# A change to a kernel

A Trainium2 kernel in raw Bass. Each change is traced through the code before it is run; then its result is given, and at the end why.

## The inputs

From the reference program:

~~~python
kernel_name = 'mk_conv_attn_hybrid_d2_conv_nchw128_r4_524494'
~~~

The reference program's inputs, by name, type and shape:

~~~text
x: float32 [8, 32, 16, 16]
L0_conv_w_off: float32 [18, 32, 3, 3]
L0_conv_b_off: float32 [18]
L0_conv_w_dcn: float32 [32, 32, 3, 3]
L1_attn_v_matrix: float32 [4, 8, 1, 32, 32]
L1_attn_q_matrix: float32 [4, 8, 1, 32, 32]
L1_ffn_gate_w: float32 [16, 32]
L1_ffn_gate_b: float32 [16]
L1_ffn_weight1: float32 [16, 33, 128]
L1_ffn_weight2: float32 [16, 129, 32]
~~~

## The kernel

This version passes the check below. Parts that the changes do not touch are left out, as marked.

~~~python
from contextlib import ExitStack
import numpy as np
import concourse.bass as bass
from concourse import mybir
F32 = mybir.dt.float32
ACT = mybir.ActivationFunctionType
ALU = mybir.AluOpType
AX = mybir.AxisListType
B, C, H, W = 8, 32, 16, 16
T = H * W
TAPS, KS = 9, 3
LAYERS, HEADS = 4, 8
E, HID, TOPK = 16, 128, 8
EPS = 1e-5
P = 128
GB = P // C
G = B // GB
PAIRS = GB // 2
BR = 4
BLOCKS = H // BR
BP = BR * W
UNITS = PAIRS * BLOCKS
WR = P // W
DENSE_ROWS = (0, WR)
LOCAL_ROWS = tuple(min(max(BR * j - 2, 0), H - WR) for j in range(BLOCKS))
NW = len(LOCAL_ROWS)
OC = 2 * TAPS
HATS = {"local": 4, "dense": 2}
RING = 3
# ... lines 30 to 54 left out
FIRST = ("identity", "pick_offsets")
def build(nc, ap):
# ... lines 57 to 59 left out
    with ExitStack() as ctx:
        def sb(name, shape):
            return ctx.enter_context(nc.sbuf_tensor(name, shape, F32))
        def sem(name):
            return ctx.enter_context(nc.semaphore(name))
        table = sb("table", [P, all_w])
        at = {}
# ... lines 67 to 70 left out
        ident = at["identity"]
        same_image3 = at["same_image"].rearrange("p (b c) -> p b c", b=GB)
# ... lines 73 to 79 left out
        gate_w = sb("gate_w", [P, G, P])
        gate_c = sb("gate_c", [P, G, P])
# ... lines 82 to 98 left out
        is_far = ctx.enter_context(nc.sbuf_tensor("is_far", [1, 1], mybir.dt.int32))
        hat_y = sb("hat_y", [P, G, UNITS * TAPS * H])
        hat_x = sb("hat_x", [P, G, UNITS * TAPS * W])
        hats = sb("hats", [P, 2 * TAPS * T])
        wts = sb("wts", [P, 2, BLOCKS * TAPS * 2 * P])
        samp = sb("samp", [P, 2, 2, T])
        samp8 = sb("samp8", [P, T])
# ... lines 106 to 108 left out
        ln_r = sb("ln_r", [P, 2, G, GB])
        ln_rep = sb("ln_rep", [P, 2, E, G, GB])
        z_t = [[sb(f"z_t{n}_{g}", [P, 2, P]) for g in range(G)] for n in range(2)]
        z = [sb(f"z{g}", [P, T]) for g in range(G)]
        gram = [sb(f"gram{g}", [P, P]) for g in range(G)]
        qg = [sb(f"qg{g}", [P, HEADS * C]) for g in range(G)]
        step = [sb(f"step{g}", [P, P]) for g in range(G)]
        step_c = [sb(f"step_c{g}", [P, P]) for g in range(G)]
        ga = [sb(f"ga{g}", [P, P]) for g in range(G)]
        x2 = [sb(f"x2_{g}", [P, T]) for g in range(G)]
        raw = sb("raw", [P, T])
        logit = sb("logit", [P, T])
        logit_r = sb("logit_r", [P, T])
        top = sb("top", [P, TOPK])
        neg_max = sb("neg_max", [P, 2])
# ... lines 124 to 127 left out
        route_t = sb("route_t", [P, 2, P])
        pool_d = sb("pool_d", [P, GB, G * E])
        pool_e = sb("pool_e", [P, E, B])
        hid_d = sb("hid_d", [P, 4, 4 * 5 * B])
        ex_d = sb("ex_d", [P, B, C])
        y = [sb(f"y{g}", [P, T]) for g in range(G)]
        bank = [ctx.enter_context(nc.psum_tensor(f"bank{i}", [P, 512], F32)) for i in range(8)]
        ring = bank[:RING]
        smp_ps = [bank[3], bank[4]]
        s8_ps = bank[5]
        conv_ps = bank[6]
        tok_ps = [bank[7], bank[6]]
        ch_ps = [bank[3], bank[2]]
        chain_ps = [bank[0], bank[1]]
        raw_ps = bank[0]
        scale_ps = bank[1]
        route_ps = [bank[1], bank[5]]
        pool_ps = bank[4]
        y_ps = [bank[3], bank[2]]
        warm_ps = bank[7]
        s = {n: sem(n) for n in (
            "x0_in", "x1_in", "tab0_in", "tab1_in", "woff_in", "wk_in", "qv_in", "ffn_in",
            "warm_set", "hid_set", "eps_set", "pad_set", "gn_var", "gn_std", "pad_done", "gn_done", "off_mm", "off_done", "gnt_mm",
            "gnt_done", "offt_mm", "offt_done", "dist_x", "abs_x", "hat_x", "dist_y", "abs_y", "hat_y", "near_n",
            "near_mm", "near_done", "prod", "tr_bank", "evac", "smp_mm", "smp0_done", "smp1_done",
            "s8_done", "conv_mm", "co_mm", "x1_done",
            "gate_mm", "gate_done", "raw_mm", "raw_done", "recip_done", "scale_rep", "scale_mm", "logit_done", "top_done", "prob_done", "route_done", "rt_mm", "rt_done",
            "pl_mm", "pl_done", "sp_mm", "sp_done", "hid_mm", "hid_done", "ex_mm", "ex_done",
            "y_mm", "y_done", "y1_done", "out_done", "vector_op", "act_table")}
        for n in ("ln_mm", "ln_sq", "ln_var", "ln_std", "zt_done", "z_tr", "z_done", "gram_mm", "gram_done",
                  "qg_mm", "qg_done", "step_mm", "step_done", "comp_done", "ga_mm", "ga_done",
                  "move_mm", "move_done", "next_mm", "att_mm", "x2_done"):
            s[n] = [sem(f"{n}{g}") for g in range(G)]
        block = ctx.enter_context(nc.Block())
        def windows(mode, j):
            return (j,) if mode == "local" else (0, NW - 1)
        def hats_of(mode, u):
            size = TAPS * P * len(windows(mode, 0))
            at_u = u % HATS[mode] * size
            return hats[:, at_u:at_u + size]
        def banks(mode, n, j):
            nw = len(windows(mode, 0))
            return n * TAPS * nw * BLOCKS // 4 + -(-TAPS * nw * (j + 1) // 4)
        PN = G * PAIRS
        U = PN * BLOCKS
        @block.sync
        def _(sp):
# ... lines 175 to 182 left out
            sp.dma_start(v_t[:], ap["v_t"]).then_inc(s["qv_in"], 16)
            sp.dma_start(gate_w[:], ap["gate_w"]).then_inc(s["ffn_in"], 16)
            sp.dma_start(gate_b[:], ap["gate_b"]).then_inc(s["ffn_in"], 16)
            sp.dma_start(w1[:], ap["w1"]).then_inc(s["ffn_in"], 16)
# ... lines 187 to 192 left out
        FFN_IN = 16 * 6
        PARTS = ((0, (0,)), (0, (1,)), (1, (0, 1)))
        def part_of(buf, k):
            g, pairs = PARTS[k]
            size = BLOCKS * TAPS * W
            return buf[:, g, pairs[0] * size:(pairs[-1] + 1) * size]
        def distance_x(eng, k):
            g, pairs = PARTS[k]
            n = len(pairs) * BLOCKS
            o = off_t[:, g, pairs[0] * BLOCKS * TAPS:(pairs[-1] + 1) * BLOCKS * TAPS, 1]
            eng.tensor_tensor(
                part_of(hat_x, k).rearrange("p (u n) -> p u n", u=n).rearrange("p u (k q) -> p u k q", k=TAPS),
                at["dx_base"].rearrange("p (k q) -> p k q", k=TAPS).unsqueeze(1).broadcast_to([P, n, TAPS, W]),
                o.rearrange("p (u k) -> p u k", k=TAPS).unsqueeze(3).broadcast_to([P, n, TAPS, W]),
                ALU.add).then_inc(s["dist_x"], 1)
        def distance_y(eng, k):
            g, pairs = PARTS[k]
            n = len(pairs)
            o = off_t[:, g, pairs[0] * BLOCKS * TAPS:(pairs[-1] + 1) * BLOCKS * TAPS, 0]
            eng.tensor_tensor(
                part_of(hat_y, k).rearrange("p (r n) -> p r n", r=n).rearrange("p r (u q) -> p r u q", q=H),
                at["dy_base"].rearrange("p (u q) -> p u q", q=H).unsqueeze(1).broadcast_to([P, n, BLOCKS * TAPS, H]),
                o.rearrange("p (r u) -> p r u", r=n).unsqueeze(3).broadcast_to([P, n, BLOCKS * TAPS, H]),
                ALU.add).then_inc(s["dist_y"], 1)
# ... lines 217 to 231 left out
        def _(dve):
            count = [0]
            def link(ins):
                count[0] += 1
                ins.then_inc(s["vector_op"], 1)
                dve.wait_ge(s["vector_op"], count[0])
            def issue(ins):
                count[0] += 1
                ins.then_inc(s["vector_op"], 1)
                return count[0]
            def group_norm(g):
                dve.wait_ge(s["x0_in"] if g == 0 else s["x1_in"], 16)
                link(dve.bn_stats(gn_stats[:, g, :], x_in[g][:]))
                r = gn_r
                dve.bn_aggr(gn_mv[:, g, :], gn_stats[:, g, :]).then_inc(s["gn_var"], 1)
                dve.wait_ge(s["gn_std"], g + 1)
                link(dve.reciprocal(r[:, g, 4:5], r[:, g, 1:2]))
                dve.wait_ge(s["pad_set"], g + 1)
                dve.tensor_scalar(gn_pad[g][:, 1:H + 1, 1:W + 1], x_in[g][:].rearrange("p (h w) -> p h w", h=H),
                                  gn_mv[:, g, 0:1], r[:, g, 4:5], ALU.subtract, ALU.mult).then_inc(s["pad_done"], 1)
            def largest(g):
                dve.wait_ge(s["off_done"], g + 1)
                link(dve.tensor_reduce(near_max[:, g:g + 1], off[g][:], AX.X, ALU.max, apply_absolute_value=True))
            def count_near():
                dve.tensor_scalar(near_max[:], near_max[:], 1.0, 0.0, ALU.is_le, ALU.add,
                                  accum_out=near_n[:]).then_inc(s["near_n"], 1)
            def decide():
                dve.wait_ge(s["near_mm"], 1)
                dve.tensor_scalar(is_far[:], bank[6][0:1, 0:1], float(G * GB * TAPS), None,
                                  ALU.is_lt).then_inc(s["near_done"], 1)
            def hat(buf, k, absd, done):
                dve.wait_ge(s[absd], k + 1)
                d = part_of(buf, k)
                dve.tensor_scalar(d, d, 1.0, 1.0, ALU.min, ALU.subtract).then_inc(s[done], 1)
            def product(mode, u):
                nr, g, v = WR if mode == "local" else H, u // UNITS, u % UNITS
                if u in (0, BLOCKS, UNITS):
                    part = (0, BLOCKS, UNITS).index(u)
                    dve.wait_ge(s["hat_x"], part + 1)
                    dve.wait_ge(s["hat_y"], part + 1)
                old = u - HATS[mode]
                if old >= 0:
                    dve.wait_ge(s["tr_bank"], banks(mode, old // BLOCKS, old % BLOCKS))
                r0 = LOCAL_ROWS[v % BLOCKS] if mode == "local" else 0
                hy = hat_y[:, g, v * TAPS * H:(v + 1) * TAPS * H].rearrange("p (k q) -> p k q", k=TAPS)[:, :, r0:r0 + nr]
                hx = hat_x[:, g, v * TAPS * W:(v + 1) * TAPS * W].rearrange("p (k q) -> p k q", k=TAPS)
                out = hats_of(mode, u).rearrange("p (k m) -> p k m", k=TAPS).rearrange("p k (r q) -> p k r q", q=W)
                for taps in ((slice(0, 4), slice(4, TAPS)) if u == 0 else (slice(0, TAPS),)):
                    n = taps.stop - taps.start
                    dve.tensor_tensor(out[:, taps], hy[:, taps].unsqueeze(3).broadcast_to([P, n, nr, W]),
                                      hx[:, taps].unsqueeze(2).broadcast_to([P, n, nr, W]),
                                      ALU.mult).then_inc(s["prod"], 1)
            def sampled(n):
                dve.wait_ge(s["smp_mm"], n + 1)
                if n >= 1:
                    dve.wait_ge(s["conv_mm"], n)
                dve.tensor_copy(samp[:, 0].rearrange("p k t -> p (k t)"), smp_ps[0][:]).then_inc(s["smp0_done"], 1)
            def x1_sum(g):
                dve.wait_ge(s["co_mm"], g + 1)
                dve.tensor_tensor(x1[g][:], conv_ps[:, 0:T], x_in[g][:], ALU.add).then_inc(s["x1_done"], 1)
            def convolve(mode):
                for u in range(U):
                    product(mode, u)
                    n, j = divmod(u, BLOCKS)
                    if j == 2 and n >= 1:
                        sampled(n - 1)
                    if u == 2:
                        hat(hat_x, 1, "abs_x", "hat_x")
                    if u == 3:
                        hat(hat_y, 1, "abs_y", "hat_y")
                    if u == BLOCKS + 1:
                        hat(hat_x, 2, "abs_x", "hat_x")
                    if u == BLOCKS + 3:
                        hat(hat_y, 2, "abs_y", "hat_y")
                    if u == UNITS + 3:
                        x1_sum(0)
                    if u == UNITS + 6:
                        ln_variance(0, 0)
                    if u == UNITS + 7:
                        ln_scale(0)
                gram_copy(0)
                sampled(PN - 1)
                x1_sum(G - 1)
            seg = lambda a: a.rearrange("p (s c) -> p s c", c=C)
            def ln_variance(n, g):
                st = lambda k: ln_s[:, n, k, g, :]
                dve.wait_ge(s["ln_sq"][g], n + 1)
                dve.tensor_reduce(st(1), seg(ln_sq[g][:]), AX.X, ALU.add).then_inc(s["ln_var"][g], 1)
            def ln_scale(g):
                st = lambda k: ln_s[:, 0, k, g, :]
                dve.wait_ge(s["ln_std"][g], 1)
                link(dve.reciprocal(st(6), st(3)))
                dve.tensor_tensor(seg(z_t[0][g][:].rearrange("p h q -> p (h q)")), seg(tok_ps[g][:, 0:T]),
                                  st(6).unsqueeze(2).broadcast_to([P, 2 * GB, C]), ALU.mult).then_inc(s["zt_done"][g], 1)
            def token_scale(g):
                dve.wait_ge(s["ln_std"][g], 2)
                dve.reciprocal(ln_r[:, :, g, :], ln_s[:, 1, 3, g, :].rearrange("p (h b) -> p h b", h=2)).then_inc(s["recip_done"], 1)
                dve.wait_ge(s["recip_done"], g + 1)
                for h in range(2):
                    dve.tensor_copy(ln_rep[:, h, :, g, :], ln_r[:, h, g, :].unsqueeze(1).broadcast_to([P, E, GB])).then_inc(s["scale_rep"], 1)
                dve.tensor_tensor(z_t[1][g][:].rearrange("p h (b c) -> p h b c", b=GB),
                                  tok_ps[g][:, 0:T].rearrange("p (h b c) -> p h b c", h=2, b=GB),
                                  ln_r[:, :, g, :].unsqueeze(3).broadcast_to([P, 2, GB, C]),
                                  ALU.mult).then_inc(s["zt_done"][g], 1)
            def gram_copy(g):
                dve.wait_ge(s["gram_mm"][g], 1)
                dve.tensor_copy(gram[g][:], tok_ps[g][:, 2 * P:3 * P]).then_inc(s["gram_done"][g], 1)
            def chain_step(l, g):
                dve.wait_ge(s["step_mm"][g], l + 1)
                dve.scalar_tensor_tensor(out=step[g][:].rearrange("p (b c) -> p b c", b=GB),
                                         in0=chain_ps[g][:, T:T + C].unsqueeze(1).broadcast_to([P, GB, C]),
                                         scalar=1.0 / (T * HEADS), in1=same_image3, op0=ALU.mult,
                                         op1=ALU.mult).then_inc(s["step_done"][g], 1)
                if l < LAYERS - 1:
                    dve.tensor_scalar(step_c[g][:].rearrange("p (b c) -> p b c", b=GB),
                                      chain_ps[g][:, T:T + C].unsqueeze(1).broadcast_to([P, GB, C]),
                                      1.0 / (T * HEADS), None, ALU.mult).then_inc(s["comp_done"][g], 1)
            def chain_gram(l, g):
                dve.wait_ge(s["ga_mm"][g], l + 1)
                dve.tensor_tensor(ga[g][:], chain_ps[g][:, T + C:T + C + P], at["same_image"],
                                  ALU.mult).then_inc(s["ga_done"][g], 1)
            def x2_sum(g):
                dve.wait_ge(s["att_mm"][g], 1)
                dve.tensor_tensor(x2[g][:], ch_ps[g][:, 0:T], x1[g][:], ALU.add).then_inc(s["x2_done"][g], 1)
            def experts():
                dve.wait_ge(s["scale_mm"], 1)
                dve.wait_ge(s["raw_done"], 1)
                dve.tensor_tensor(logit[:], scale_ps[:, 0:T], raw[:], ALU.mult).then_inc(s["logit_done"], 1)
                dve.wait_ge(s["logit_done"], 1)
                dve.max(top[:], logit[:]).then_inc(s["top_done"], 1)
                dve.wait_ge(s["top_done"], 1)
                link(dve.tensor_scalar(neg_max[:, 0:1], top[:, 0:1], gate_b[:, 0:1], -1.0, ALU.add, ALU.mult))
                dve.tensor_scalar(neg_max[:, 1:2], neg_max[:, 0:1], gate_b[:, 0:1], None, ALU.add).then_inc(s["top_done"], 1)
                link(dve.match_replace(logit_r[:], top[:], logit[:], -3.0e38))
                issue(dve.tensor_tensor(chosen[:], logit[:], logit_r[:], ALU.not_equal))
                dve.wait_ge(s["prob_done"], 1)
                link(dve.reciprocal(prob_s[:, 1:2], prob_s[:, 0:1]))
                for h in range(2):
                    q = slice(h * P, (h + 1) * P)
                    dve.scalar_tensor_tensor(out=route[:, q], in0=prob[:, q], scalar=prob_s[:, 1:2], in1=chosen[:, q],
                                             op0=ALU.mult, op1=ALU.mult).then_inc(s["route_done"], 1)
                dve.wait_ge(s["pl_mm"], 1)
                dve.tensor_tensor(pool_d[:], pool_ps[:, 0:G * E].unsqueeze(1).broadcast_to([P, GB, G * E]), same_image3,
                                  ALU.mult).then_inc(s["pl_done"], 1)
                dve.wait_ge(s["sp_mm"], 1)
                dve.tensor_tensor(pool_e[:].rearrange("p e (g b) -> p g e b", g=G),
                                  bank[5][:, 0:P].rearrange("p (b g e) -> p g e b", b=GB, g=G),
                                  at["quarter_expert"].unsqueeze(1).unsqueeze(3).broadcast_to([P, G, E, GB]),
                                  ALU.mult).then_inc(s["sp_done"], 1)
                dve.wait_ge(s["ex_mm"], 1)
                for g in range(G):
                    b = slice(g * GB, (g + 1) * GB)
                    dve.tensor_tensor(ex_d[:, b], bank[7][:, 0:C].unsqueeze(1).broadcast_to([P, GB, C]),
                                      at["own_image"][:, b].unsqueeze(2).broadcast_to([P, GB, C]),
                                      ALU.mult).then_inc(s["ex_done"], 1)
                dve.wait_ge(s["y_mm"], 1)
                dve.tensor_copy(y[0][:], y_ps[0][:, 0:T]).then_inc(s["y_done"], 1)
# ... lines 389 to 405 left out
            with dve.If(far_flag):
                convolve("dense")
            count[0] = links
            with dve.Else():
                convolve("local")
            chain_step(0, 0)
            ln_variance(0, 1)
            chain_gram(0, 0)
            ln_scale(1)
            gram_copy(1)
            for l in range(1, LAYERS):
                chain_step(l, 0)
                if l < LAYERS - 1:
                    chain_gram(l, 0)
                chain_step(l - 1, 1)
                chain_gram(l - 1, 1)
            x2_sum(0)
            ln_variance(1, 0)
            chain_step(LAYERS - 1, 1)
            token_scale(0)
            x2_sum(1)
            ln_variance(1, 1)
            token_scale(1)
# ... lines 429 to 431 left out
        def _(act):
# ... lines 433 to 435 left out
            def group_norm(g):
                act.wait_ge(s["gn_var"], g + 1)
                act.activation(gn_r[:, g, 1:2], gn_mv[:, g, 1:2], ACT.Sqrt, bias=eps[:, 0:1]).then_inc(s["gn_std"], 1)
            def contiguous(g):
                act.wait_ge(s["pad_done"], g + 1)
                act.copy(gn[g][:].rearrange("p (h w) -> p h w", h=H),
                         gn_pad[g][:, 1:H + 1, 1:W + 1]).then_inc(s["gn_done"], 1)
            def offsets(g):
                act.wait_ge(s["off_mm"], g + 1)
                if g == 0:
                    act.wait_ge(s["woff_in"], 32)
                act.activation(off[g][:], bank[g][0:GB * OC, 0:T], ACT.Identity,
                               bias=b_off[0:GB * OC, 0:1]).then_inc(s["off_done"], 1)
            def windows_t(g):
                act.wait_ge(s["gnt_mm"], g + 1)
                act.copy(gn_t[g][:].rearrange("p w q -> p (w q)"), bank[2 + g][:]).then_inc(s["gnt_done"], 1)
            def magnitude(buf, k, dist, absd):
                act.wait_ge(s[dist], k + 1)
                d = part_of(buf, k)
                act.activation(d, d, ACT.Abs).then_inc(s[absd], 1)
            def sampled(n):
                act.wait_ge(s["smp_mm"], n + 1)
                if n >= 1:
                    act.wait_ge(s["conv_mm"], n)
                act.copy(samp[:, 1].rearrange("p k t -> p (k t)"), smp_ps[1][:]).then_inc(s["smp1_done"], 1)
                g, pr = divmod(n, PAIRS)
                if pr == PAIRS - 1:
                    if g:
                        act.wait_ge(s["co_mm"], g)
                    act.copy(samp8[:], s8_ps[:, 0:T]).then_inc(s["s8_done"], 1)
            def convolve(mode):
                nw = len(windows(mode, 0))
                per = TAPS * BLOCKS * nw // 4
                for n in range(PN):
                    if n >= 2:
                        act.wait_ge(s["smp_mm"], n - 1)
                    for i in range(per):
                        if n >= 1 and i == 2 * TAPS * nw // 4:
                            sampled(n - 1)
                        if n == PN - 1 and i == TAPS * nw // 4:
                            ln_square(0, 0)
                        if n == PN - 1 and i == 3 * TAPS * nw // 4:
                            ln_root(0, 0)
                        if n == 0 and i == 3 * TAPS * nw // 4:
                            magnitude(hat_x, 2, "dist_x", "abs_x")
                        if n == 1 and i == 2 * TAPS * nw // 4:
                            magnitude(hat_y, 2, "dist_y", "abs_y")
                        f = n * per + i
                        act.wait_ge(s["tr_bank"], f + 1)
                        act.copy(wts[:, n % 2, 512 * i:512 * i + 512], ring[f % RING][:]).then_inc(s["evac"], 1)
                sampled(PN - 1)
            def ln_square(n, g):
                act.wait_ge(s["ln_mm"][g], n + 1)
                act.activation(ln_sq[g][:], tok_ps[g][:, 0:T], ACT.Square).then_inc(s["ln_sq"][g], 1)
            def ln_root(n, g):
                act.wait_ge(s["ln_var"][g], n + 1)
                act.activation(ln_s[:, n, 3, g, :], ln_s[:, n, 1, g, :], ACT.Sqrt, bias=eps[:, 0:1],
                               scale=1.0 / C).then_inc(s["ln_std"][g], 1)
            def z_copy(g):
                act.wait_ge(s["z_tr"][g], 1)
                act.copy(z[g][:], ch_ps[g][:, 0:T]).then_inc(s["z_done"][g], 1)
            def chain_heads(l, g):
                act.wait_ge(s["qg_mm"][g], l + 1)
                act.copy(qg[g][:], chain_ps[g][:, 0:T]).then_inc(s["qg_done"][g], 1)
            def chain_next(l, g):
                act.wait_ge(s["next_mm"][g], l + 1)
                act.copy(gram[g][:], chain_ps[g][:, T + C:T + C + P]).then_inc(s["gram_done"][g], 1)
            def chain_move(l, g):
                act.wait_ge(s["move_mm"][g], l + 1)
                act.copy(z[g][:], ch_ps[g][:, 0:T]).then_inc(s["move_done"][g], 1)
            def gate_center():
                act.wait_ge(s["gate_mm"], 1)
                act.copy(gate_c[:].rearrange("p g n -> p (g n)"), bank[4][:, 0:G * P]).then_inc(s["gate_done"], 1)
            for g in range(G):
                group_norm(g)
            for g in range(G):
                contiguous(g)
            offsets(0)
            magnitude(hat_x, 0, "dist_x", "abs_x")
# ... lines 515 to 520 left out
            act.wait_ge(s["offt_mm"], 2)
            act.copy(off_t[:, 1].rearrange("p u a -> p (u a)"), bank[5][:, 0:UNITS * OC]).then_inc(s["offt_done"], 1)
            act.wait_ge(s["near_done"], 1)
            far_flag = act.value_load(is_far[0:1, 0:1], min_val=0, max_val=1)
            with act.If(far_flag):
                convolve("dense")
            with act.Else():
                convolve("local")
            chain_heads(0, 0)
            z_copy(0)
            ln_square(0, 1)
            ln_root(0, 1)
            chain_next(0, 0)
            chain_move(0, 0)
            chain_heads(1, 0)
            chain_heads(0, 1)
            z_copy(1)
            gate_center()
            for l in range(1, LAYERS):
                if l < LAYERS - 1:
                    chain_next(l, 0)
                chain_next(l - 1, 1)
                if l < LAYERS - 1:
                    chain_move(l, 0)
                    chain_heads(l + 1, 0)
                chain_move(l - 1, 1)
                chain_heads(l, 1)
            ln_square(1, 0)
            ln_root(1, 0)
            ln_square(1, 1)
            act.wait_ge(s["raw_mm"], 1)
            act.copy(raw[:], raw_ps[:, 0:T]).then_inc(s["raw_done"], 1)
            ln_root(1, 1)
            act.wait_ge(s["act_table"], 1)
# ... lines 555 to 560 left out
            for h in range(2):
                act.wait_ge(s["rt_mm"], h + 1)
                act.copy(route_t[:, h, :], route_ps[h][:, 0:P]).then_inc(s["rt_done"], 1)
            act.wait_ge(s["hid_mm"], 1)
            act.wait_ge(s["hid_set"], 1)
            act.activation(hid_d[:].rearrange("p q (e n) -> p q e n", e=4)[:, :, :, 0:B],
                           bank[6][:, 0:P].rearrange("p (q e n) -> p q e n", q=4, e=4), ACT.Gelu).then_inc(s["hid_done"], 1)
            act.wait_ge(s["y_mm"], 2)
            act.copy(y[1][:], y_ps[1][:, 0:T]).then_inc(s["y1_done"], 1)
            act.wait_ge(s["y1_done"], 1)
            act.dma_start(ap["out"][1], y[1][:]).then_inc(s["out_done"], 16)
        @block.tensor
        def _(pe):
            def keep_busy(n):
                pe.wait_ge(s["warm_set"], 1)
                for _ in range(n):
                    pe.matmul(warm_ps[:, 0:T], warm[:, 0:P], warm[:], start=True, stop=True)
            def fill(n, out):
                for _ in range(n):
                    pe.matmul(out[:, 0:P], warm[:, 0:P], warm[:, 0:P], start=True, stop=True)
            def offsets(g, taps):
                pe.wait_ge(s["pad_done"], g + 1)
                if g == 0:
                    pe.wait_ge(s["woff_in"], 32)
                for t in taps:
                    dy, dx = divmod(t, KS)
                    mm = pe.matmul(bank[g][0:GB * OC, 0:T], w_off[:, t, :], gn_pad[g][:, dy:dy + H, dx:dx + W],
                                   start=(t == 0), stop=(t == TAPS - 1))
                if t == TAPS - 1:
                    mm.then_inc(s["off_mm"], 1)
            def windows_t(g):
                pe.wait_ge(s["gn_done"], g + 1)
                for w, r in enumerate(LOCAL_ROWS):
                    mm = pe.transpose(bank[2 + g][:, w * P:(w + 1) * P], gn[g][:, r * W:(r + WR) * W], ident)
                mm.then_inc(s["gnt_mm"], 1)
            def offsets_t(g):
                pe.wait_ge(s["off_done"], g + 1)
                if g == 0:
                    pe.wait_ge(s["tab0_in"], 16)
                out = bank[4 + g][:, 0:UNITS * OC].rearrange("p (r j c) -> p r j c", r=PAIRS, j=BLOCKS)
                pick = at["pick_offsets"][0:GB * OC].rearrange("p (r i c) -> p r i c", r=PAIRS, i=2)
                for j in range(BLOCKS):
                    for i in range(2):
                        mm = pe.matmul(out[i * BP:(i + 1) * BP, :, j, :], off[g][:, j * BP:(j + 1) * BP],
                                       pick[:, :, i, :], start=True, stop=True)
                mm.then_inc(s["offt_mm"], 1)
            def count_near():
                pe.wait_ge(s["tab1_in"], 16)
                pe.wait_ge(s["near_n"], 1)
                pe.matmul(bank[6][0:1, 0:1], near_n[:], at["row_channels"][0:GB * OC, :], start=True,
                          stop=True).then_inc(s["near_mm"], 1)
            def transposes(mode, u, half):
                n, j = divmod(u, BLOCKS)
                nw = len(windows(mode, 0))
                per = TAPS * BLOCKS * nw // 4
                pe.wait_ge(s["prod"], half + 1 if u == 0 else u + 2)
                for i in (range(4 * nw), range(4 * nw, TAPS * nw))[half]:
                    slot = j * TAPS * nw + i
                    f = n * per + slot // 4
                    if slot % 4 == 0 and f >= RING:
                        pe.wait_ge(s["evac"], f - RING + 1)
                    mm = pe.transpose(ring[f % RING][:, (slot % 4) * P:(slot % 4 + 1) * P],
                                      hats_of(mode, u)[:, i * P:(i + 1) * P], ident)
                    if slot % 4 == 3:
                        mm.then_inc(s["tr_bank"], 1)
            def sample(mode, u, i):
                n, j = divmod(u, BLOCKS)
                g, pr = divmod(n, PAIRS)
                nw = len(windows(mode, 0))
                if j == 0 and n:
                    pe.wait_ge(s[f"smp{i}_done"], n)
                if j == 0 and pr == 0 and g:
                    pe.wait_ge(s["s8_done"], g)
                pe.wait_ge(s["evac"], banks(mode, n, j))
                w = wts[:, n % 2, 0:BLOCKS * TAPS * nw * P].rearrange("q (j k m) -> q j k m", j=BLOCKS, k=TAPS)
                w = w.rearrange("q j k (h i p) -> q j k h i p", h=nw, i=2)
                b = 2 * pr + i
                for h, win in enumerate(windows(mode, j)):
                    lhs = gn_t[g][:, win, b * C:(b + 1) * C]
                    for jj in range(4):
                        pe.matmul(
                            smp_ps[i][jj * C:(jj + 1) * C, :].rearrange("p (k t) -> p k t", k=2)[:, :, j * BP:(j + 1) * BP],
                            lhs, w[:, j, jj:TAPS - 1:4, h, i, :], start=(h == 0), stop=(h == nw - 1),
                            tile_position=(0, jj * C))
                    mm = pe.matmul(s8_ps[b * C:(b + 1) * C, j * BP:(j + 1) * BP], lhs, w[:, j, TAPS - 1, h, i, :],
                                   start=(h == 0), stop=(h == nw - 1), tile_position=(0, b * C))
                if j == BLOCKS - 1 and i == 1:
                    mm.then_inc(s["smp_mm"], 1)
            def contract(n):
# ... lines 650 to 662 left out
                if pr == PAIRS - 1:
                    pe.wait_ge(s["s8_done"], g + 1)
                    pe.matmul(conv_ps[:, 0:T], w_k8[:], samp8[:], start=False, stop=True,
                              skip_group_check=True).then_inc(s["co_mm"], 1)
            def convolve(mode):
                pe.wait_ge(s["gnt_done"], G)
                for u in range(U):
                    transposes(mode, u, 0)
                    transposes(mode, u, 1)
                    if u > BLOCKS and u % BLOCKS == 2:
                        contract(u // BLOCKS - 1)
                    if u >= 2:
                        sample(mode, u - 2, 0)
                        sample(mode, u - 2, 1)
                    if u == UNITS + 3:
                        center(0, 0)
                for u in range(U - 2, U):
                    for i in range(2):
                        sample(mode, u, i)
                    if u == U - 2:
                        gram_start(0)
                pe.wait_ge(s["qv_in"], 32)
                chain_heads(0, 0)
                contract(PN - 1)
            def center(n, g):
                src = (x1, x2)[n]
                if n == 0:
                    pe.wait_ge(s["x1_done"], g + 1)
                else:
                    pe.wait_ge(s["x2_done"][g], 1)
                for h in range(2):
                    mm = pe.matmul(tok_ps[g][:, h * P:(h + 1) * P], src[g][:, h * P:(h + 1) * P], at["center"],
                                   start=True, stop=True)
                mm.then_inc(s["ln_mm"][g], 1)
            def gram_start(g):
                pe.wait_ge(s["zt_done"][g], 1)
                for b in range(GB):
                    q = slice(b * C, (b + 1) * C)
                    for h in range(2):
                        for r in range(4):
                            mm = pe.matmul(tok_ps[g][r * C:(r + 1) * C, 2 * P + b * C:2 * P + (b + 1) * C], z_t[0][g][:, h, q],
                                           z_t[0][g][:, h, q], start=(h == 0), stop=(h == 1), tile_position=(0, r * C),
                                           skip_group_check=True)
                mm.then_inc(s["gram_mm"][g], 1)
            def z_back(g):
                pe.wait_ge(s["zt_done"][g], 1)
                for h in range(2):
                    mm = pe.transpose(ch_ps[g][:, h * P:(h + 1) * P], z_t[0][g][:, h, :], ident)
                mm.then_inc(s["z_tr"][g], 1)
            def chain_heads(l, g):
                pe.wait_ge(s["gram_done"][g], l + 1)
                for b in range(GB):
                    for r in range(4):
                        rows = slice(r * C, (r + 1) * C)
                        mm = pe.matmul(chain_ps[g][rows, b * 2 * C:(b + 1) * 2 * C], gram[g][rows, b * C:(b + 1) * C],
                                       q_t[rows, l, :], start=True, stop=True, tile_position=(r * C, r * C),
                                       skip_group_check=True)
                mm.then_inc(s["qg_mm"][g], 1)
            def chain_part(l, g):
                pe.wait_ge(s["qg_done"][g], l + 1)
                pe.matmul(chain_ps[g][:, T:T + C], ident, at["step_identity"], start=True, stop=False, skip_group_check=True)
                for half in range(2):
                    for b in range(GB):
                        at_b = b * 2 * C + half * C
                        mm = pe.matmul(chain_ps[g][b * C:(b + 1) * C, T:T + C], qg[g][:, at_b:at_b + C], v_t[:, l, half, :],
                                       start=False, stop=(half == 1), tile_position=(0, b * C), skip_group_check=True)
                mm.then_inc(s["step_mm"][g], 1)
            def chain_gram(l, g):
                pe.wait_ge(s["step_done"][g], l + 1)
                if l < LAYERS - 1:
                    pe.wait_ge(s["comp_done"][g], l + 1)
                pe.matmul(chain_ps[g][:, T + C:T + C + P], gram[g][:], step[g][:], start=True,
                          stop=True).then_inc(s["ga_mm"][g], 1)
            def chain_next(l, g):
                pe.wait_ge(s["ga_done"][g], l + 1)
                pe.matmul(chain_ps[g][:, T + C:T + C + P], step_c[g][:], ga[g][:],
                          start=True, stop=True).then_inc(s["next_mm"][g], 1)
            def chain_move(l, g):
                pe.wait_ge(s["step_done"][g], l + 1)
                if l:
                    pe.wait_ge(s["move_done"][g], l)
                else:
                    pe.wait_ge(s["z_done"][g], 1)
                pe.matmul(ch_ps[g][:, 0:T], step[g][:], z[g][:], start=True, stop=True).then_inc(s["move_mm"][g], 1)
            def attend(g):
                pe.wait_ge(s["step_done"][g], LAYERS)
                pe.wait_ge(s["move_done"][g], LAYERS - 1)
                pe.matmul(ch_ps[g][:, 0:T], step[g][:], z[g][:], start=True, stop=True).then_inc(s["att_mm"][g], 1)
            def gate_center():
                pe.wait_ge(s["ffn_in"], FFN_IN)
                for g in range(G):
                    mm = pe.matmul(bank[4][:, g * P:(g + 1) * P], at["center"], gate_w[:, g, :], start=True, stop=True)
                mm.then_inc(s["gate_mm"], 1)
            def gate(g):
                if g == 0:
                    pe.wait_ge(s["gate_done"], 1)
                mm = pe.matmul(raw_ps[:, 0:T], gate_c[:, g, :], x2[g][:], start=(g == 0), stop=(g == G - 1))
                if g == G - 1:
                    mm.then_inc(s["raw_mm"], 1)
            def experts():
                pe.wait_ge(s["scale_rep"], 2 * G)
                for h in range(2):
                    mm = pe.transpose(scale_ps[:, h * P:(h + 1) * P], ln_rep[:, h].rearrange("p e g b -> p (e g b)"), ident)
                mm.then_inc(s["scale_mm"], 1)
                for g in range(G):
                    pe.matmul(y_ps[g][:, 0:T], ident, x2[g][:], start=True, stop=False, skip_group_check=True)
                fill(8, bank[4])
                for h in range(2):
                    pe.wait_ge(s["route_done"], h + 1)
                    pe.transpose(route_ps[h][:, 0:P], route[:, h * P:(h + 1) * P], ident).then_inc(s["rt_mm"], 1)
                pe.matmul(bank[6][:, 0:P], b1[:], at["expert_columns"][0:E, :], start=True, stop=False,
                          skip_group_check=True)
                pe.wait_ge(s["rt_done"], 2)
# ... lines 776 to 803 left out
                for g in range(G):
                    pe.wait_ge(s["ex_done"], g + 1)
                    pe.matmul(y_ps[g][:, 0:T], ex_d[:, g * GB:(g + 1) * GB, :].rearrange("p b o -> p (b o)"), route[:],
                              start=False, stop=True, skip_group_check=True).then_inc(s["y_mm"], 1)
            keep_busy(5)
            offsets(0, range(TAPS))
# ... lines 810 to 820 left out
                convolve("dense")
            with pe.Else():
                convolve("local")
            z_back(0)
            chain_part(0, 0)
            center(0, 1)
            chain_gram(0, 0)
            chain_move(0, 0)
            chain_next(0, 0)
            gram_start(1)
            chain_heads(1, 0)
            chain_heads(0, 1)
            z_back(1)
            chain_part(1, 0)
            gate_center()
            for l in range(1, LAYERS):
                if l < LAYERS - 1:
                    chain_gram(l, 0)
                chain_part(l - 1, 1)
                if l < LAYERS - 1:
                    chain_next(l, 0)
                    chain_move(l, 0)
                else:
                    attend(0)
                chain_gram(l - 1, 1)
                if l < LAYERS - 1:
                    chain_heads(l + 1, 0)
                chain_move(l - 1, 1)
                chain_next(l - 1, 1)
                if l < LAYERS - 1:
                    chain_part(l + 1, 0)
                chain_heads(l, 1)
            center(1, 0)
            chain_part(LAYERS - 1, 1)
            gate(0)
            attend(1)
            center(1, 1)
            gate(1)
            experts()
def kernel(x, L0_conv_w_off, L0_conv_b_off, L0_conv_w_dcn, L1_attn_v_matrix, L1_attn_q_matrix,
           L1_ffn_gate_w, L1_ffn_gate_b, L1_ffn_weight1, L1_ffn_weight2):
# ... lines 862 to 874 left out
    a["b_off"][:GB * OC, 0] = np.tile(np.asarray(L0_conv_b_off), GB)
# ... lines 876 to 897 left out
    ap = {n: nc.dram_tensor("in_" + n, v.shape, F32, kind="ExternalInput").ap() for n, v in a.items()}
    ap["out"] = nc.dram_tensor("out", (G, P, T), F32, kind="ExternalOutput").ap()
# ... lines 900 to 903 left out
~~~

## The check

Each version is built for the chip and then run in the instruction-level simulator with its race detector on. The run must end, and the outputs must be finite and agree with the reference within bounds. A version can fail by a data race, a semaphore race, a deadlock, NaN or inf, wrong values, a read of memory that it has not written, or a refusal by the build. The simulator fills memory that was never written with NaN and refuses most reads of bytes that still belong to an earlier tile.

## Change 1, to the kernel above

~~~diff
--- before.py
+++ after.py
@@ -112,9 +112,8 @@
         z = [sb(f"z{g}", [P, T]) for g in range(G)]
         gram = [sb(f"gram{g}", [P, P]) for g in range(G)]
         qg = [sb(f"qg{g}", [P, HEADS * C]) for g in range(G)]
-        step = [sb(f"step{g}", [P, P]) for g in range(G)]
-        step_c = [sb(f"step_c{g}", [P, P]) for g in range(G)]
-        ga = [sb(f"ga{g}", [P, P]) for g in range(G)]
+        step = [sb(f"step{g}", [P, C]) for g in range(G)]
+        ga = [sb(f"ga{g}", [P, C]) for g in range(G)]
         x2 = [sb(f"x2_{g}", [P, T]) for g in range(G)]
         raw = sb("raw", [P, T])
         logit = sb("logit", [P, T])
@@ -131,14 +130,16 @@
         hid_d = sb("hid_d", [P, 4, 4 * 5 * B])
         ex_d = sb("ex_d", [P, B, C])
         y = [sb(f"y{g}", [P, T]) for g in range(G)]
-        bank = [ctx.enter_context(nc.psum_tensor(f"bank{i}", [P, 512], F32)) for i in range(8)]
+        banks = ctx.enter_context(nc.psum_tensor("banks", [P, 8, 512], F32))
+        bank = [banks[:, i] for i in (3, 7, 2, 1, 4, 5, 6, 0)]
         ring = bank[:RING]
         smp_ps = [bank[3], bank[4]]
         s8_ps = bank[5]
         conv_ps = bank[6]
-        tok_ps = [bank[7], bank[6]]
+        tok_ps = [bank[7], bank[7]]
         ch_ps = [bank[3], bank[2]]
         chain_ps = [bank[0], bank[1]]
+        next_ps = [banks[:, 3 + g:7 + g, 512 - C:512] for g in range(G)]
         raw_ps = bank[0]
         scale_ps = bank[1]
         route_ps = [bank[1], bank[5]]
@@ -155,7 +156,7 @@
             "pl_mm", "pl_done", "sp_mm", "sp_done", "hid_mm", "hid_done", "ex_mm", "ex_done",
             "y_mm", "y_done", "y1_done", "out_done", "vector_op", "act_table")}
         for n in ("ln_mm", "ln_sq", "ln_var", "ln_std", "zt_done", "z_tr", "z_done", "gram_mm", "gram_done",
-                  "qg_mm", "qg_done", "step_mm", "step_done", "comp_done", "ga_mm", "ga_done",
+                  "qg_mm", "qg_done", "step_mm", "step_done", "ga_mm", "ga_done",
                   "move_mm", "move_done", "next_mm", "att_mm", "x2_done"):
             s[n] = [sem(f"{n}{g}") for g in range(G)]
         block = ctx.enter_context(nc.Block())
@@ -165,7 +166,7 @@
             size = TAPS * P * len(windows(mode, 0))
             at_u = u % HATS[mode] * size
             return hats[:, at_u:at_u + size]
-        def banks(mode, n, j):
+        def filled(mode, n, j):
             nw = len(windows(mode, 0))
             return n * TAPS * nw * BLOCKS // 4 + -(-TAPS * nw * (j + 1) // 4)
         PN = G * PAIRS
@@ -271,7 +272,7 @@
                     dve.wait_ge(s["hat_y"], part + 1)
                 old = u - HATS[mode]
                 if old >= 0:
-                    dve.wait_ge(s["tr_bank"], banks(mode, old // BLOCKS, old % BLOCKS))
+                    dve.wait_ge(s["tr_bank"], filled(mode, old // BLOCKS, old % BLOCKS))
                 r0 = LOCAL_ROWS[v % BLOCKS] if mode == "local" else 0
                 hy = hat_y[:, g, v * TAPS * H:(v + 1) * TAPS * H].rearrange("p (k q) -> p k q", k=TAPS)[:, :, r0:r0 + nr]
                 hx = hat_x[:, g, v * TAPS * W:(v + 1) * TAPS * W].rearrange("p (k q) -> p k q", k=TAPS)
@@ -338,18 +339,11 @@
                 dve.tensor_copy(gram[g][:], tok_ps[g][:, 2 * P:3 * P]).then_inc(s["gram_done"][g], 1)
             def chain_step(l, g):
                 dve.wait_ge(s["step_mm"][g], l + 1)
-                dve.scalar_tensor_tensor(out=step[g][:].rearrange("p (b c) -> p b c", b=GB),
-                                         in0=chain_ps[g][:, T:T + C].unsqueeze(1).broadcast_to([P, GB, C]),
-                                         scalar=1.0 / (T * HEADS), in1=same_image3, op0=ALU.mult,
-                                         op1=ALU.mult).then_inc(s["step_done"][g], 1)
-                if l < LAYERS - 1:
-                    dve.tensor_scalar(step_c[g][:].rearrange("p (b c) -> p b c", b=GB),
-                                      chain_ps[g][:, T:T + C].unsqueeze(1).broadcast_to([P, GB, C]),
-                                      1.0 / (T * HEADS), None, ALU.mult).then_inc(s["comp_done"][g], 1)
+                dve.tensor_scalar(step[g][:], chain_ps[g][:, T:T + C], 1.0 / (T * HEADS), None,
+                                  ALU.mult).then_inc(s["step_done"][g], 1)
             def chain_gram(l, g):
                 dve.wait_ge(s["ga_mm"][g], l + 1)
-                dve.tensor_tensor(ga[g][:], chain_ps[g][:, T + C:T + C + P], at["same_image"],
-                                  ALU.mult).then_inc(s["ga_done"][g], 1)
+                dve.tensor_copy(ga[g][:], chain_ps[g][:, T + C:T + 2 * C]).then_inc(s["ga_done"][g], 1)
             def x2_sum(g):
                 dve.wait_ge(s["att_mm"][g], 1)
                 dve.tensor_tensor(x2[g][:], ch_ps[g][:, 0:T], x1[g][:], ALU.add).then_inc(s["x2_done"][g], 1)
@@ -409,17 +403,20 @@
             with dve.Else():
                 convolve("local")
             chain_step(0, 0)
+            chain_gram(0, 0)
             ln_variance(0, 1)
-            chain_gram(0, 0)
             ln_scale(1)
             gram_copy(1)
+            chain_step(1, 0)
             for l in range(1, LAYERS):
-                chain_step(l, 0)
                 if l < LAYERS - 1:
                     chain_gram(l, 0)
+                if l == LAYERS - 1:
+                    x2_sum(0)
                 chain_step(l - 1, 1)
                 chain_gram(l - 1, 1)
-            x2_sum(0)
+                if l < LAYERS - 1:
+                    chain_step(l + 1, 0)
             ln_variance(1, 0)
             chain_step(LAYERS - 1, 1)
             token_scale(0)
@@ -499,13 +496,13 @@
                 act.copy(qg[g][:], chain_ps[g][:, 0:T]).then_inc(s["qg_done"][g], 1)
             def chain_next(l, g):
                 act.wait_ge(s["next_mm"][g], l + 1)
-                act.copy(gram[g][:], chain_ps[g][:, T + C:T + C + P]).then_inc(s["gram_done"][g], 1)
+                act.copy(gram[g][:].rearrange("p (b c) -> p b c", b=GB), next_ps[g]).then_inc(s["gram_done"][g], 1)
             def chain_move(l, g):
                 act.wait_ge(s["move_mm"][g], l + 1)
                 act.copy(z[g][:], ch_ps[g][:, 0:T]).then_inc(s["move_done"][g], 1)
             def gate_center():
                 act.wait_ge(s["gate_mm"], 1)
-                act.copy(gate_c[:].rearrange("p g n -> p (g n)"), bank[4][:, 0:G * P]).then_inc(s["gate_done"], 1)
+                act.copy(gate_c[:].rearrange("p g n -> p (g n)"), tok_ps[0][:, 0:G * P]).then_inc(s["gate_done"], 1)
             for g in range(G):
                 group_norm(g)
             for g in range(G):
@@ -529,23 +526,24 @@
             chain_heads(0, 0)
             z_copy(0)
             ln_square(0, 1)
+            chain_move(0, 0)
             ln_root(0, 1)
             chain_next(0, 0)
-            chain_move(0, 0)
             chain_heads(1, 0)
+            z_copy(1)
             chain_heads(0, 1)
-            z_copy(1)
             gate_center()
             for l in range(1, LAYERS):
                 if l < LAYERS - 1:
+                    chain_move(l, 0)
                     chain_next(l, 0)
+                chain_move(l - 1, 1)
+                if l < LAYERS - 1:
+                    chain_heads(l + 1, 0)
                 chain_next(l - 1, 1)
-                if l < LAYERS - 1:
-                    chain_move(l, 0)
-                    chain_heads(l + 1, 0)
-                chain_move(l - 1, 1)
+                if l == LAYERS - 1:
+                    ln_square(1, 0)
                 chain_heads(l, 1)
-            ln_square(1, 0)
             ln_root(1, 0)
             ln_square(1, 1)
             act.wait_ge(s["raw_mm"], 1)
@@ -631,7 +629,7 @@
                     pe.wait_ge(s[f"smp{i}_done"], n)
                 if j == 0 and pr == 0 and g:
                     pe.wait_ge(s["s8_done"], g)
-                pe.wait_ge(s["evac"], banks(mode, n, j))
+                pe.wait_ge(s["evac"], filled(mode, n, j))
                 w = wts[:, n % 2, 0:BLOCKS * TAPS * nw * P].rearrange("q (j k m) -> q j k m", j=BLOCKS, k=TAPS)
                 w = w.rearrange("q j k (h i p) -> q j k h i p", h=nw, i=2)
                 b = 2 * pr + i
@@ -690,6 +688,10 @@
                     pe.wait_ge(s["x1_done"], g + 1)
                 else:
                     pe.wait_ge(s["x2_done"][g], 1)
+                    if g:
+                        pe.wait_ge(s["zt_done"][0], 2)
+                    else:
+                        pe.wait_ge(s["gate_done"], 1)
                 for h in range(2):
                     mm = pe.matmul(tok_ps[g][:, h * P:(h + 1) * P], src[g][:, h * P:(h + 1) * P], at["center"],
                                    start=True, stop=True)
@@ -719,8 +721,11 @@
                                        skip_group_check=True)
                 mm.then_inc(s["qg_mm"][g], 1)
             def chain_part(l, g):
+                for b in range(GB):
+                    rows = slice(b * C, (b + 1) * C)
+                    pe.matmul(chain_ps[g][rows, T:T + C], ident[rows, rows], at["step_identity"][rows, :], start=True, stop=False,
+                              tile_position=(b * C, b * C), skip_group_check=True)
                 pe.wait_ge(s["qg_done"][g], l + 1)
-                pe.matmul(chain_ps[g][:, T:T + C], ident, at["step_identity"], start=True, stop=False, skip_group_check=True)
                 for half in range(2):
                     for b in range(GB):
                         at_b = b * 2 * C + half * C
@@ -729,29 +734,40 @@
                 mm.then_inc(s["step_mm"][g], 1)
             def chain_gram(l, g):
                 pe.wait_ge(s["step_done"][g], l + 1)
-                if l < LAYERS - 1:
-                    pe.wait_ge(s["comp_done"][g], l + 1)
-                pe.matmul(chain_ps[g][:, T + C:T + C + P], gram[g][:], step[g][:], start=True,
-                          stop=True).then_inc(s["ga_mm"][g], 1)
+                for b in range(GB):
+                    rows = slice(b * C, (b + 1) * C)
+                    mm = pe.matmul(chain_ps[g][rows, T + C:T + 2 * C], gram[g][rows, rows], step[g][rows, :], start=True, stop=True,
+                                   tile_position=(b * C, b * C), skip_group_check=True)
+                mm.then_inc(s["ga_mm"][g], 1)
             def chain_next(l, g):
                 pe.wait_ge(s["ga_done"][g], l + 1)
-                pe.matmul(chain_ps[g][:, T + C:T + C + P], step_c[g][:], ga[g][:],
-                          start=True, stop=True).then_inc(s["next_mm"][g], 1)
+                for r in range(4):
+                    for b in range(GB):
+                        rows = slice(b * C, (b + 1) * C)
+                        mm = pe.matmul(next_ps[g][r * C:(r + 1) * C, b], step[g][rows, :], ga[g][rows, :], start=True,
+                                       stop=True, tile_position=(b * C, r * C), skip_group_check=True)
+                mm.then_inc(s["next_mm"][g], 1)
+            def move(g):
+                for b in range(GB):
+                    rows = slice(b * C, (b + 1) * C)
+                    mm = pe.matmul(ch_ps[g][rows, 0:T], step[g][rows, :], z[g][rows, :], start=True, stop=True,
+                                   tile_position=(b * C, b * C), skip_group_check=True)
+                return mm
             def chain_move(l, g):
                 pe.wait_ge(s["step_done"][g], l + 1)
                 if l:
                     pe.wait_ge(s["move_done"][g], l)
                 else:
                     pe.wait_ge(s["z_done"][g], 1)
-                pe.matmul(ch_ps[g][:, 0:T], step[g][:], z[g][:], start=True, stop=True).then_inc(s["move_mm"][g], 1)
+                move(g).then_inc(s["move_mm"][g], 1)
             def attend(g):
                 pe.wait_ge(s["step_done"][g], LAYERS)
                 pe.wait_ge(s["move_done"][g], LAYERS - 1)
-                pe.matmul(ch_ps[g][:, 0:T], step[g][:], z[g][:], start=True, stop=True).then_inc(s["att_mm"][g], 1)
+                move(g).then_inc(s["att_mm"][g], 1)
             def gate_center():
                 pe.wait_ge(s["ffn_in"], FFN_IN)
                 for g in range(G):
-                    mm = pe.matmul(bank[4][:, g * P:(g + 1) * P], at["center"], gate_w[:, g, :], start=True, stop=True)
+                    mm = pe.matmul(tok_ps[0][:, g * P:(g + 1) * P], at["center"], gate_w[:, g, :], start=True, stop=True)
                 mm.then_inc(s["gate_mm"], 1)
             def gate(g):
                 if g == 0:
@@ -824,35 +840,36 @@
             z_back(0)
             chain_part(0, 0)
             center(0, 1)
+            chain_move(0, 0)
             chain_gram(0, 0)
-            chain_move(0, 0)
             chain_next(0, 0)
+            chain_heads(1, 0)
             gram_start(1)
-            chain_heads(1, 0)
-            chain_heads(0, 1)
             z_back(1)
             chain_part(1, 0)
+            chain_heads(0, 1)
             gate_center()
             for l in range(1, LAYERS):
                 if l < LAYERS - 1:
+                    chain_move(l, 0)
                     chain_gram(l, 0)
+                else:
+                    attend(0)
                 chain_part(l - 1, 1)
                 if l < LAYERS - 1:
                     chain_next(l, 0)
-                    chain_move(l, 0)
-                else:
-                    attend(0)
+                chain_move(l - 1, 1)
                 chain_gram(l - 1, 1)
                 if l < LAYERS - 1:
                     chain_heads(l + 1, 0)
-                chain_move(l - 1, 1)
                 chain_next(l - 1, 1)
                 if l < LAYERS - 1:
                     chain_part(l + 1, 0)
+                else:
+                    center(1, 0)
                 chain_heads(l, 1)
-            center(1, 0)
+            gate(0)
             chain_part(LAYERS - 1, 1)
-            gate(0)
             attend(1)
             center(1, 1)
             gate(1)
~~~

### Trace

1. The hunks, in order.
- SBUF: `step` and `ga` shrink to `[P, C]`, and `step_c` is gone.
- PSUM: one tensor `banks`. `bank[0..7]` become physical 3, 7, 2, 1, 4, 5, 6, 0. Both `tok_ps` are bank[7]. `next_ps[g]` is physical 3+g to 6+g, columns 480:512.
- Semaphore `comp_done` is removed, and the function `banks` is renamed `filled`.
- DVE: `chain_step` is one `tensor_scalar`, `chain_gram` a copy of columns 288:320. The main sequence is reordered.
- ACT: `chain_next` reads `next_ps`, `gate_center` reads `tok_ps[0]`, and the order changes.
- PE: `center` gains waits. `chain_part` puts tiled identity matmuls ahead of its `qg_done` wait. `chain_gram`, `chain_next` and `move` are tiled 32×32. `gate_center` moves to `tok_ps[0]`, and the order changes.

2. Shapes and values. The old masked `step` was block diagonal; the new one holds block b at rows 32b to 32b+31. `chain_gram` multiplies `gram[g][rows, rows]` by `step[g][rows, :]`, the block the mask kept. `chain_next` writes step_bᵀ·ga_b into every row group r and bank b. ACT then copies (b, c) into `gram`, the replicated layout that `gram_start` makes, and `chain_heads` reads `gram[g][rows, b*C:(b+1)*C]` from it. `ident[rows, rows]` with `step_identity[rows, :]` gives the rows the full identity product gave. Values agree.

3. Are the tile positions legal? `next_ps[g][r*C:(r+1)*C, b]` has operands at partition 32b and output at 32r, matching `tile_position=(b * C, r * C)`. Row tile b writes only bank 3+g+b, so two row tiles never meet in one bank there. In `move`, `chain_gram` and the identity group, row tile b uses quadrant b alone. The `qg` accumulation spans all rows and follows in the same column tile. Its `start=False` adds to bits set by that quadrant's identity matmul, and no other start hits that quadrant of the bank between them. No fault here.

4. Does `next_ps[1]` overwrite `next_ps[0]` (both use physical 4, 5, 6 at 480:512)? First trip: PE `chain_next(0, 0)`, then `chain_heads(1, 0)` waits `gram_done[0]` >= 2, which ACT raises after its read. At l=1, `chain_next(1, 0)` is followed by `chain_heads(2, 0)` waiting for 3 before `chain_next(0, 1)`. `chain_heads(1, 1)` waits `gram_done[1]` >= 2 before l=2 writes again. At l=3 only `chain_next(2, 1)` runs. Between `chain_next(1, 0)` and its copy, PE writes ch_ps[1] (physical 2) and chain_ps[1] (physical 7), both outside 3 to 6. After `chain_next(0, 1)`, `chain_part(2, 0)` writes physical 3, outside 4 to 7. These banks are separated.

5. Earlier tenants of physical 4, 5 and 6: smp_ps[1], s8 and conv. `chain_next(0, 0)` follows `center(0, 1)`, which waits `x1_done` >= 2, so DVE has read conv_ps. That sum needs `co_mm` = 2, whose matmul waits for the final `s8_done`; on ACT that copy follows the smp_ps[1] copy. Lines of `contract` are left out, but this chain is printed.

6. Shared `tok_ps` (physical 0). `center(0, 1)` comes after `chain_heads(0, 0)` waited `gram_done[0]` >= 1, so `gram_copy(0)` has finished. `gate_center` comes after `chain_heads(0, 1)` waited `gram_done[1]` >= 1. `center(1, 0)` waits `gate_done`, and `center(1, 1)` waits `zt_done[0]` >= 2, which is `token_scale(0)`. The last reader, `token_scale(1)`, precedes `route_done` on DVE's in-order queue, and the printed PE code waits for that. All closed.

7. Removed wait: `comp_done` covered a second DVE read of 256:288. That read is gone; `chain_gram` waits `step_done` before it writes 288:320 in the bank.

8. Overwrites in SBUF. `chain_step(2, 0)` waits `step_mm[0]` >= 3, raised by PE after `chain_next(1, 0)` and `chain_move(1, 0)` read `step`. The Trainium skill states that matmuls start and complete in program order, so those reads are over. `ga` is rewritten only after a later `ga_mm`. `z` is rewritten after `move_mm`.

9. Can the new orders deadlock? PE `gram_start(1)` needs `zt_done[1]`: DVE `ln_scale(1)` needs ACT `ln_root(0, 1)`, which needs DVE `ln_variance(0, 1)`, ACT `ln_square(0, 1)` and PE `center(0, 1)`. Middle trip l=1: PE part(0,1), next(1,0), move(0,1), gram(0,1), heads(2,0); DVE gram(1,0), step(0,1), gram(0,1), step(2,0); ACT move(1,0), next(1,0), move(0,1), heads(2,0), next(0,1). Each wait points backwards. Last trip: `attend(0)` feeds `x2_sum(0)`, then `center(1, 0)`; DVE does step(2,1) and gram(2,1) before `ln_variance(1, 0)`. `center(1, 1)` waits for `token_scale(0)`, which needs `ln_root(1, 0)`, placed before `ln_square(1, 1)`. No cycle.

10. The hoisted identity group. `chain_heads(0, 0)` on PE fills chain_ps[0] columns 0:256 and raises `qg_mm`. ACT then runs `act.copy(qg[g][:], chain_ps[g][:, 0:T])` over all four quadrants of physical bank 3. PE meanwhile goes through `contract(3)` and `z_back(0)`, then issues `pe.matmul(chain_ps[g][rows, T:T + C], ident[rows, rows], ...)` into columns 256:288 of that bank, all four quadrants. Does anything before it wait for the ACT copy? `contract` waits at most for sampled(3)'s copies, which precede the qg copy on ACT; `z_back(0)` waits `zt_done[0]` >= 1, older still. `qg_done` is waited one line after the group. Nothing orders them.

11. Do disjoint columns save it? The Trainium skill's PSUM page says a TensorE write against a ScalarE read in the same bank and quadrant raises a collision, even at disjoint columns, and that guarding goes by bank × quadrant. So this is a bank conflict. It recurs: `chain_part(2, 0)` follows `chain_heads(2, 0)` and `chain_next(0, 1)`, whose waits `gram_done[0]` >= 3 and `ga_done[1]` >= 1 say nothing of the third qg copy. `chain_part(3, 1)` after `gate(0)` is the same for physical 7. The earlier code had the `qg_done` wait in front of every write of the group.

12. Weighing. Layout, arithmetic, space (SBUF shrinks) and wait order all hold. The one open place is the identity matmuls against ACT's qg copy in one bank with no semaphore between. Bytes do not overlap, so a byte-only detector would let it through; the check names data races and the rule is by bank. The forecast is a PSUM bank conflict, first at `chain_part(0, 0)` against ACT `chain_heads(0, 0)`.

Verdict before the run: it fails with a data race (chance of passing: 36 in 100).

### Result

The version failed with a data race.

~~~text
PsumBankConflict: PSUM bank conflict (core 0): Activation READ(banks) and the earlier PE WRITE(banks) both use PSUM bank 3, partitions 0-31, and nothing orders them: the earlier instruction is PE instruction #424 and engine Activation is only synchronized with PE instructions through #416.
Prior Instruction I-2150 :  PE Matmult out=[dt.float32@banks_set+1792:[[4096, 32], [1, 32]]] in=[dt.float32@table_set+1049:[[1489, 32], [1, 32]], dt.float32@table_set:[[1489, 32], [1, 32]]] start_tensor_calc=True stop_tensor_calc=False tile_size=(32, 32) tile_position=(0, 0) 
Current Instruction I-665 : ACT TensorCopy wait:S[qg_mm0]>=1 out=[dt.float32@qg0_set:[[256, 128], [1, 256]]] in=[dt.float32@banks_set+1536:[[4096, 128], [1, 256]]]  update:S[qg_done0]++1
~~~

## Trying a fix

Step 10 found this fault. PE #424 (I-2150) is the `chain_part(0, 0)` identity matmul, and I-665 is the copy raising `qg_done0`; both use bank 3. The existing wait must precede the group. Moving it inside `chain_part` mends every layer and both `g`.

~~~diff
--- before.py
+++ after.py
@@ -722,9 +722,9 @@
                 mm.then_inc(s["qg_mm"][g], 1)
             def chain_part(l, g):
+                pe.wait_ge(s["qg_done"][g], l + 1)
                 for b in range(GB):
                     rows = slice(b * C, (b + 1) * C)
                     pe.matmul(chain_ps[g][rows, T:T + C], ident[rows, rows], at["step_identity"][rows, :], start=True, stop=False,
                               tile_position=(b * C, b * C), skip_group_check=True)
-                pe.wait_ge(s["qg_done"][g], l + 1)
                 for half in range(2):
                     for b in range(GB):
~~~

Each identity group now follows the `qg` copy of its own layer, so PE writes neither physical bank 3 nor 7 under that read. The wait was already in the same function and no signal lay between its old and new places, so no deadlock and no count change arises. The remaining risk is a second bank conflict hidden behind the first, among `next_ps`, `tok_ps` or left-out lines; the printed waits appear to separate those, so a pass is likely. Chance of passing: 87 in 100.

The patched version passed the check.

The run confirms that with the wait first the check finds no fault, also at the later layers that the failing run never reached; the patched version was not run on a chip. The patch cures the fault, with order that the bank needs. It gives up one part of the change, the identity matmuls issued ahead of the `qg_done` wait, and so their overlap with the copy. The tiling of that group stays.

## Why change 1 failed

The deciding rule is in both the message and the Trainium skill's PSUM page: two engines on one bank and quadrant need ordering, even at disjoint columns. Before the change the wait for the copy stood in front of every matmul of `chain_part`, so it protected the bank as well as the data in `qg`.

The results on a chip can be harmed. The page reports that overlapping TensorE writes and ScalarE reads raise `PSUM_COLLISION` and mostly give the reader wrong data. Whether the two overlap in time here was not run.

The trace in hindsight. The forecast was right. Step 10 decided it by asking what orders the hoisted identity matmuls against ACT's qg copy, and step 11 supplied the bank rule. Step 10 rests partly on left-out lines of `contract`, where it says what that function waits for; the message bears it out, since ACT and PE were unordered. One detail there is wrong: of the copies of `sampled(3)`, the one that raises `smp0_done` runs on DVE, not on ACT. It does not wait for the qg copy either, so the conclusion stands. The doubt in step 12 about "a byte-only detector" is settled: the check works by bank and partitions. The patched version keeps the tiled layout, the shared `tok_ps`, the `next_ps` banks and the new orders, which supports steps 2 to 9 in the simulator. The repeats in step 11, `chain_part(2, 0)` and `chain_part(3, 1)`, were not reached by the failing run, and the patched version orders them too.

To carry over. When PE matmuls are hoisted above a semaphore wait, check whether that wait also kept them apart from another engine's read or write of the same PSUM bank and quadrant, even where the columns differ and the hoisted matmuls do not use the data waited for.
